# A change to a kernel

A Trainium2 kernel in raw Bass. Each change is traced through the code before it is run; then its result is given, and at the end why.

## The inputs

From the reference program:

~~~python
kernel_name = 'mk_hybrid_d1_jaxref_r8_67dea5'
~~~

The reference program's inputs, by name, type and shape:

~~~text
L0_attn_a_x: float32 [8, 512, 128]
L0_attn_a_Wi: float32 [128, 512]
L0_attn_a_bi: float32 [512]
L0_attn_a_Wx: float32 [256, 384]
L0_attn_a_bx: float32 [384]
L0_attn_a_Wdt: float32 [64, 256]
L0_attn_a_bdt: float32 [256]
L0_attn_a_A_log: float32 [256, 64]
L0_attn_a_Dp: float32 [256]
L0_attn_a_Wo: float32 [256, 128]
L0_attn_a_bo: float32 [128]
L0_attn_a_gamma: float32 [128]
L0_attn_a_beta: float32 [128]
L0_attn_b_Lambda_re: float32 [64]
L0_attn_b_Lambda_im: float32 [64]
L0_attn_b_B: float32 [64, 128, 2]
L0_attn_b_C: float32 [128, 64, 2]
L0_attn_b_D: float32 [128]
L0_attn_b_log_step: float32 [64, 1]
L0_ffn_Wg: float32 [128, 8]
L0_ffn_W1: float32 [8, 128, 256]
L0_ffn_W2: float32 [8, 128, 256]
L0_ffn_W3: float32 [8, 256, 128]
~~~

## The kernel

This version passes the check below. Parts that the changes do not touch are left out, as marked.

~~~python
from contextlib import ExitStack
import concourse.bass as bass
from concourse import mybir
ALU = mybir.AluOpType
ACT = mybir.ActivationFunctionType
F32 = mybir.dt.float32
BF16 = mybir.dt.bfloat16
I32 = mybir.dt.int32
AX_X = mybir.AxisListType.X
NB, L, D = 8, 512, 128
DI, NS = 256, 64
E, HID = 8, 256
TT = L // 128
PAIRS = DI // 2
HALF = PAIRS // 2
QUADS, PER_QUAD = 4, 16
# ... lines 17 to 20 left out
CHUNKS, PER_CHUNK = 4, 4
SUM_AT = 6
WEIGH_LAG, SUM_LAG = 3, 6
ACT_LAG, SILU_LAG, AQ_LAG = 3, 3, 2
# ... lines 25 to 36 left out
def tile_slot(m, j, step=0):
    at = silu_at(m, j) + step
    return max(0, at - PAIRS) if is_late_tile(m, j) else at
def output_slot(m, e):
    return LATE_OUTPUTS[e] if is_late_output(m, e) else silu_at(m, 2 * e) + OUTPUT_STEPS[e % 2]
# ... lines 42 to 54 stand in the diff
PE_STEPS = [
    (5, "post", "Y", "z"), (MOE_AT[1] - 2, "post", "Y", "x1T"), (MOE_AT[1], "post", "Y", "lg1"),
    (S5_AT + 6, "post", "Y", "uT"), (S5_AT + 8, "post", "H", "P1"), (S5_AT + 8, "post", "Y", "P2"),
# ... lines 58 to 65 stand in the diff
        PE_STEPS.append((tile_slot(_m, _j), _kind, _bank, f"h{_m}_{_j}"))
        PE_STEPS.append((tile_slot(_m, _j, GATED_STEPS[_j % 4]), _kind, _bank, f"g{_m}_{_j}"))
    for _e in range(E):
        PE_STEPS.append((output_slot(_m, _e), "late" if is_late_output(_m, _e) else "post", "Y", f"y{_m}_{_e}"))
PE_STEPS.sort(key=lambda s: (s[0], KINDS.index(s[1])))
SLOT = {name: slot for slot, _, _, name in PE_STEPS}
BANK = {name: bank for _, _, bank, name in PE_STEPS}
# ... lines 73 to 81 left out
    return sorted(([] if late else [(MOE_AT[m], "lg", 0)]) + [(SLOT[f"h{m}_{j}"], "h", j) for j in tiles_in(m, late)]
                  + [(SLOT[f"g{m}_{j}"], "g", j) for j in tiles_in(m, late)]
                  + [(SLOT[f"y{m}_{e}"], "y", e) for e in outputs_in(m, late)], key=lambda s: s[0])
# ... lines 85 to 88 left out
                  + ([] if late else [(MOE_AT[m] + GAP_STEP, "gap", 0)])
                  + [(SLOT[f"y{m}_{e}"] + WEIGH_LAG + n, "y", 2 * e + n) for e in outputs_in(m, late) for n in range(2)],
                  key=lambda s: s[0])
# ... lines 92 to 98 stand in the diff
    def before(self, name):
        bank = BANK[name]
        return self.begin(bank) + [s[3] for s in PE_STEPS if s[2] == bank and self.on[s[1]]].index(name)
# ... lines 102 to 108 left out
def known(n, below):
    return isinstance(n, int) and n < below
def weave(pair, tasks):
    todo = [[t, next(t, None)] for t in tasks]
    for slot in range(PAIRS if pair else 0):
        pair(slot)
        for t in todo:
            while t[1] is not None and t[1] <= slot:
                t[1] = next(t[0], None)
    while any(t[1] is not None for t in todo):
        t = min((t for t in todo if t[1] is not None), key=lambda t: t[1])
        t[1] = next(t[0], None)
def hybrid_kernel(nc, x, Wi, bi, Wx, bx, Wdt, bdt, A_log, Dp, Wo, bo, gamma, beta, Lre, Lim, SB, SC, SD, log_step,
                  Wg, W1, W2, W3, c_ident, c_sel, c_wsum, c_rev, u_rows, out):
    d_rows = nc.dram_tensor("d_rows", (NB, DI, L), F32, kind="Internal").ap()
    b_rows = nc.dram_tensor("b_rows", (NB, NS, L), F32, kind="Internal").ap()
    with ExitStack() as ctx:
        def sb(name, shape, dt=F32):
            return ctx.enter_context(nc.sbuf_tensor(name, shape, dt))
        def sem(name):
            return ctx.enter_context(nc.semaphore(name))
        wi = sb("wi", [128, 2 * DI]); wx = sb("wx", [128, 2, 2 * NS + DI])
        wdt = sb("wdt", [NS, DI]); wo = sb("wo", [128, 2, D]); wg = sb("wg", [128, E])
        w1 = sb("w1", [128, E, HID]); w2 = sb("w2", [128, E, HID]); w3 = sb("w3", [128, E, 2, D])
# ... lines 133 to 141 stand in the diff
        cosT = sb("cosT", [128, L]); sinT = sb("sinT", [128, L]); rT = sb("rT", [128, L]); sdt = sb("sdt", [128, 1])
        xnew = sb("xnew", [128, TT, D]); xn = sb("xn", [128, TT, D]); xnT = sb("xnT", [128, L])
        th = sb("th", [128, 2, L]); vh = sb("vh", [128, 2, L]); spa, du, dl = th, th, vh
        xs = sb("xs", [128, 2, L]); sres = sb("sres", [128, 2, L])
        steps_and_b = sb("steps_and_b", [128, L]); cm = sb("cm", [128, 2, L])
        dr = sb("dr", [128, 2, QUADS, L]); ur = sb("ur", [128, 2, QUADS, L]); br = sb("br", [128, PER_QUAD, L])
        cg = sb("cg", [128, 2, L]); xd = sb("xd", [128, 2, L]); resa = sb("resa", [128, TT, D])
# ... lines 149 to 155 stand in the diff
        sbt, sct = z[0:NS, 0:2, :].rearrange("p a c -> p (a c)").rearrange("p (h j) -> p h j", j=2), z[:, 2, :].rearrange("p (n j) -> p n j", j=2)
        bb, cc = nrm[0:NS, :, :], x1[:, 0:2, :].rearrange("p j (c n) -> p j c n", c=2)
        zt = [tq[:, 0, :], tq[:, 1, :], sq[:, 0, :], sq[:, 1, :]]
        yT = zt[2]
        banks = {n: ctx.enter_context(nc.psum_tensor("bank" + n, [128, 512], F32)) for n in "HGY"}
        da = [ctx.enter_context(nc.psum_tensor(f"da{j}", [128, 2, 512], F32)) for j in range(D_RING)]
# ... lines 162 to 170 stand in the diff
        b_in = [sem(f"b_in{c}") for c in range(CHUNKS)]
        decay_ready = sem("decay_ready"); product_ready = sem("product_ready")
# ... lines 173 to 183 stand in the diff
        def turns(pre_a, scan, post, late, first=()):
            weave(None, [pre_a(Turn(-1, True, False, False, 0, 0, 0))] + list(first))
            scan(Turn(0, True, False, False, 1, 0, 0))
# ... lines 187 to 193 left out
        def tasks_of(t, pre_a, post, late):
            return ([late(t)] if t.late else []) + ([post(t)] if t.post else []) + ([pre_a(t)] if t.pre else [])
        @block.sync
        def _(sp):
            def load(signal, dst, src):
                sp.dma_start(dst, src).then_inc(signal, 16)
# ... lines 200 to 216 left out
            def store_b(t):
                i = t.b + 1
                sp.wait_ge(drained[BANK["stepsB"]], t.before("stepsB") + 1)
                sp.dma_start(b_rows[i], steps_and_b[NS:2 * NS, :]).then_inc(b_stored, 16)
            def rows_of(rows_, i, half):
                return rows_[i, 128 * half:128 * half + 128, :]
            def store_steps(t, half):
                i = t.b + 1
                sp.wait_ge(drained[BANK[f"dt{half}"]], t.before(f"dt{half}") + 1)
                sp.dma_start(rows_of(d_rows, i, half).rearrange("(i q) t -> q i t", q=QUADS), dl[:, half, :]).then_inc(steps_stored[half], 16)
            def store_inputs(t, half):
                i = t.b + 1
                sp.wait_ge(inputs_ready, 2 * i + half + 1)
                sp.dma_start(rows_of(u_rows, i, half).rearrange("(i q) t -> q i t", q=QUADS), du[:, half, :]).then_inc(inputs_stored[half], 16)
            def spread_rows(rows_, i, half, dst, landed):
                src = rows_of(rows_, i, half).rearrange("(i q) t -> i (q t)", q=QUADS)
                sp.dma_start(dst[:, half, :, :].rearrange("p q t -> p (q t)"), src.unsqueeze(1).to_broadcast([32, QUADS, QUADS * L])).then_inc(landed[half], 16)
            def load_steps(i, half):
                sp.wait_ge(steps_stored[half], 16 * i + 16)
# ... lines 236 to 238 left out
            def load_inputs(i, half):
                sp.wait_ge(inputs_stored[half], 16 * i + 16)
# ... lines 241 to 243 left out
            def load_b(i, chunk):
# ... lines 245 to 247 left out
                src = b_rows[i].rearrange("(j n) t -> j (n t)", j=QUADS)[:, PER_CHUNK * chunk * L:PER_CHUNK * (chunk + 1) * L]
                sp.dma_start(br[:, PER_CHUNK * chunk:PER_CHUNK * (chunk + 1), :].rearrange("p n t -> p (n t)"),
                             src.unsqueeze(0).to_broadcast([32, QUADS, PER_CHUNK * L])).then_inc(b_in[chunk], 16)
            def pre_a(t):
                i = t.b + 1
                first = known(t.b, 0)
                if not first:
                    yield PRE_AT - 14
                    sp.wait_ge(normed[0], 4 * i)
                    sp.dma_start(xnew[:, :, :], x[i].rearrange("(a p) c -> p a c", p=128)).then_inc(x_in, 16)
# ... lines 258 to 280 left out
            def post(t):
                c = t.b - 1
                yield 0
                if not known(c, 1):
                    sp.wait_ge(moments_ready[4], 4 * c)
                sp.dma_start(x1[:, :, :], x[c].rearrange("(a p) c -> p a c", p=128)).then_inc(residual_in, 16)
            def late(t):
                c = t.b - 2
                yield SLOT["y2_7"] + 8
                sp.wait_ge(added, 2 * E * (c + 1))
                sp.dma_start(out[c].rearrange("(a p) c -> p a c", p=128), x2[:, :, :]).then_inc(x_out, 16)
            def scan(t):
                def pair(k):
# ... lines 294 to 299 left out
            sp.wait_ge(x_out, 16 * NB)
        @block.tensor
        def _(pe):
            def claim(t, name):
                pe.wait_ge(drained[BANK[name]], t.before(name))
                return banks[BANK[name]]
            def is_filled(t, name, ins):
                ins.then_inc(filled[BANK[name]], 1)
# ... lines 308 to 312 left out
            for n in "HGY":
                pe.sem_inc(filled[n], 1)
            pe.wait_ge(first_loads, 16 * FIRST_LOADS)
            def setup():
                yield SETUP_ROWS_AT
                pe.wait_ge(loads, 16 * PROJECTION_LOADS)
                pe.wait_ge(ones_ready, 1)
                nc.tensor.matmul(ys[:, 0:3 * D], ones1, rows[:, :, :].rearrange("a n c -> a (n c)"),
                                 start=True, stop=True).then_inc(rows_spread, 1)
            def diagonal_setup():
                yield MATRICES_AT
                pe.wait_ge(late_loads, 16 * LATE_LOADS)
                pe.wait_ge(matrices_ready, 1)
# ... lines 326 to 330 left out
            def pre_a(t):
                i = t.b + 1
                yield SLOT["xnT"]
                pe.wait_ge(normed[0], 4 * i + 4)
                turn_tiles(t, "xnT", lambda a: xn[:, a, :])
                for m in range(4):
                    yield SLOT[f"in{m}"]
                    p = claim(t, f"in{m}")
                    if m == 0:
                        pe.wait_ge(drained[BANK["xnT"]], t.before("xnT") + 1)
                    is_filled(t, f"in{m}", nc.tensor.matmul(p[:, :], wi[:, m * 128:(m + 1) * 128], xnT[:, :],
                                                            start=True, stop=True))
                for name, lhs in (("stepsB", lambda k: wx[:, k, 0:2 * NS]), ("C0", lambda k: wx[:, k, 2 * NS:2 * NS + 128]),
                                  ("C1", lambda k: wx[:, k, 2 * NS + 128:2 * NS + 256])):
                    yield SLOT[name]
                    p = claim(t, name)
                    if name == "stepsB":
                        for m in range(2):
                            pe.wait_ge(drained[BANK[f"in{m}"]], t.before(f"in{m}") + 1)
                    for k in range(2):
                        ins = nc.tensor.matmul(p[:, :], lhs(k), xs[:, k, :], start=(k == 0), stop=(k == 1))
                    is_filled(t, name, ins)
                for m in range(2):
                    yield SLOT[f"dt{m}"]
                    p = claim(t, f"dt{m}")
                    if m == 0:
                        pe.wait_ge(drained[BANK["stepsB"]], t.before("stepsB") + 1)
                    is_filled(t, f"dt{m}", nc.tensor.matmul(p[:, :], wdt[:, m * 128:(m + 1) * 128], steps_and_b[0:NS, :],
                                                            start=True, stop=True))
            def moe(t, m, is_late):
                c = t.b - 1
                lnk = {1: 2, 2: 4}[m]
                if not is_late:
                    yield SLOT[f"x{2 * m - 1}T"]
                    if m == 1:
                        pe.wait_ge(expert_loads, 16 * EXPERT_LOADS)
                    pe.wait_ge(normed[lnk], 4 * c + 4)
                    turn_tiles(t, f"x{2 * m - 1}T", lambda a: nrm[:, a, :])
                for slot, name, n in moe_pe(m, is_late):
# ... lines 370 to 380 left out
                    else:
                        p = claim(t, f"y{m}_{n}")
                        if is_late and not is_late_tile(m, 2 * n + 1):
# ... lines 384 to 391 stand in the diff
                                                       w3[:, n, k, :], start=(k == 0), stop=(k == 1))
                        is_filled(t, f"y{m}_{n}", ins)
            def post(t):
# ... lines 395 to 397 left out
                pe.wait_ge(direct_ready, 2 * c + 2)
# ... lines 399 to 410 left out
                pe.wait_ge(normed[3], 4 * c + 4)
                turn_tiles(t, "uT", lambda a: nrm[:, a, :])
                yield SLOT["P1"]
                for k, name in enumerate(("P1", "P2")):
                    p = claim(t, name)
                    if k == 0:
                        pe.wait_ge(drained[BANK["uT"]], t.before("uT") + 1)
# ... lines 418 to 422 left out
                pe.wait_ge(drained[BANK["P2"]], t.before("P2") + 1)
                is_filled(t, "s5", nc.tensor.matmul(p[:, :], mc[:, 1, :], zt[1], start=False, stop=True))
                yield SLOT["s5t"]
                pe.wait_ge(drained[BANK["s5"]], t.before("s5") + 1)
# ... lines 427 to 430 left out
            def scan(t):
                def sum_states(group):
                    n, half = group % PER_QUAD, group // PER_QUAD
                    pe.wait_ge(scanned, PAIRS * t.b + 4 * group + 4)
                    if n == 0:
                        if known(32 * t.b + group, 1):
                            pe.wait_ge(setup_done, 1)
# ... lines 438 to 443 left out
                def pair(k):
# ... lines 445 to 453 left out
        def _(act):
            A = nc.scalar.activation
            def got(t, name):
                act.wait_ge(filled[BANK[name]], t.before(name) + 1)
                return banks[BANK[name]]
            def copy_out(t, name, dst, src=None, func=ACT.Copy, **kw):
                p = got(t, name)
                A(dst, p[:, :] if src is None else src(p), func, **kw).then_inc(drained[BANK[name]], 1)
# ... lines 462 to 488 stand in the diff
                i = t.b + 1
                yield from normalize(0, i, LN_AT[0], xnew, xn)
# ... lines 491 to 520 stand in the diff
                act.wait_ge(abs_ready, 2 * i + 2)
                A(spa[:, :, :], spa[:, :, :], ACT.Exp, scale=-1.0).then_inc(exp_ready, 1)
# ... lines 523 to 528 stand in the diff
                    yield SLOT[f"x{2 * m - 1}T"] + ACT_LAG
                    copy_out(t, f"x{2 * m - 1}T", nT[:, :])
                w0 = 3 * E * (2 * c + m - 1)
                a0 = E * (2 * c + m - 1)
# ... lines 533 to 543 stand in the diff
                        if e == 0 and n == 0:
                            act.wait_ge(drained[BANK[f"lg{m}"]], t.before(f"lg{m}") + 1)
                        if n == 0 and not (e == 0 and known(a0, 1)):
                            act.wait_ge(added, a0 + e)
                        for a in range(2 * n, 2 * n + 2):
                            ins = A(yk[:, a, :], p[:, a * 128:(a + 1) * 128], ACT.Copy, scale=rt[:, 0, a, e:e + 1])
                            if a < TT - 1:
                                ins.then_inc(weighted, 1)
                        if n == 1:
# ... lines 553 to 560 stand in the diff
                copy_out(t, "uT", nT[:, :])
                yield from normalize(4, c, LN_AT[4], x2, nrm)
                yield from moe(t, 2, False)
            def late(t):
                yield from moe(t, 2, True)
            def skips(t):
                b = t.b
                for half in range(2):
                    yield GATES_AT + 3 * half
                    if half == 0 and t.post:
                        act.wait_ge(filled[BANK["z"]], t.before("z") + 1)
                    A(xd[:, half, :], xs[:, half, :], ACT.Copy, scale=dps_[:, half:half + 1]).then_inc(skip_ready, 1)
            def scan(t):
                def pair(k):
                    half, n, q = tile_of(k)
                    duo = k // 2
                    if k == 0 and known(t.b, 1):
                        act.wait_ge(setup_done, 1)
# ... lines 579 to 582 left out
                    A(da[duo % D_RING][:, k % 2, 1:L], dr[:, half, q, 1:L], ACT.Exp,
                      scale=nega[:, QUADS * half + q, n:n + 1]).then_inc(decay_ready, 1)
                weave(pair, [skips(t)] + tasks_of(t, pre_a, post, late))
            turns(pre_a, scan, post, late, [setup(), diagonal_setup()])
# ... lines 587 to 612 stand in the diff
                        for m in range(4):
                            pool.wait_ge(drained[BANK[f"in{m}"]], t.before(f"in{m}") + 1)
                    pool.wait_ge(drained[BANK[f"dt{half}"]], t.before(f"dt{half}") + 1)
                    G.tensor_tensor(du[:, half, :], dl[:, half, :], xs[:, half, :], ALU.mult).then_inc(inputs_ready, 1)
            def expert_sums(t, m, is_late):
                c = t.b - 2 if is_late else t.b - 1
                total = (x1, x2)[m - 1]
                for e in outputs_in(m, is_late):
                    yield SLOT[f"y{m}_{e}"] + SUM_LAG
                    pool.wait_ge(weighted, 3 * (E * (2 * c + m - 1) + e + 1))
                    pool.wait_ge(drained["Y"], t.before(f"y{m}_{e}") + 1)
                    if e > 0:
                        pool.wait_ge(added, E * (2 * c + m - 1) + e)
# ... lines 626 to 632 stand in the diff
                pool.wait_ge(normed[1], 4 * c + 4)
                G.tensor_tensor(nrm[:, :, :], nrm[:, :, :], bcs[:, 1:2, :].to_broadcast([128, TT, D]), ALU.mult).then_inc(scaled_ready, 1)
# ... lines 635 to 644 stand in the diff
            def gates(t):
                b = t.b
                for half in range(2):
                    yield GATES_AT + 3 + 3 * half
                    if half == 0:
                        if not known(b, 1):
                            pool.wait_ge(ys_taken, 2 * b)
                        pool.wait_ge(c_ready, b + 1)
                    G.tensor_tensor(cg[:, half, :], cm[:, half, :], sres[:, half, :], ALU.mult).then_inc(gate_ready, 1)
                    yield GATES_AT + 4 + 3 * half
                    pool.wait_ge(skip_ready, 2 * b + half + 1)
                    G.tensor_tensor(xd[:, half, :], xd[:, half, :], sres[:, half, :], ALU.mult).then_inc(direct_ready, 1)
                yield RES_AT
                if t.post:
                    pool.wait_ge(x1_ready, b)
                pool.wait_ge(normed[0], 4 * b + 4)
                G.tensor_tensor(resa[:, :, :], xn[:, :, :], bcs[:, 0:1, :].to_broadcast([128, TT, D]), ALU.add).then_inc(res_ready, 1)
            def scan(t):
                def pair(k):
# ... lines 664 to 667 left out
                    if k == 0 and known(t.b, 1):
                        pool.wait_ge(setup_done, 1)
# ... lines 670 to 672 left out
                        pool.wait_ge(b_in[n // PER_CHUNK], 16 * t.b + 16)
                    freed = before_in_ring(duo, W_RING)
                    if not known(DUOS * t.b + freed, 0):
# ... lines 676 to 682 stand in the diff
            V = nc.vector
            step = [0]
            def got(t, name):
                v.wait_ge(filled[BANK[name]], t.before(name) + 1)
                return banks[BANK[name]]
            def drain(name, ins):
                ins.then_inc(drained[BANK[name]], 1)
            def link(ins):
                step[0] += 1
                ins.then_inc(setup_chain, 1)
            def settle():
                v.wait_ge(setup_chain, step[0])
            def chain(ins):
# ... lines 696 to 713 stand in the diff
                v.wait_ge(setup_a, 1)
                chain(V.tensor_scalar(nega[:, :, :], al[:, :, :], -1.0, None, ALU.mult))
                v.wait_ge(rows_spread, 1)
                chain(V.tensor_copy(bcs[:, :, :].rearrange("p n c -> p (n c)"), ys[:, 0:3 * D]))
# ... lines 718 to 730 stand in the diff
                chain(V.scalar_tensor_tensor(S(8), S(10), -6.28125, S(8), ALU.mult, ALU.add))
                chain(V.scalar_tensor_tensor(S(8), S(10), -(2 * PI - 6.28125), S(8), ALU.mult, ALU.add))
                chain(V.tensor_scalar(S(4), S(8), 0.5, None, ALU.mult))
# ... lines 734 to 736 left out
                v.sem_inc(angles_ready, 1)
                yield SETUP_AT
                v.wait_ge(diagonal_a, 4)
# ... lines 740 to 772 left out
                link(V.scalar_tensor_tensor(bb[:, 1, :], sbt[:, :, 1], fr, bb[:, 2, :], ALU.mult, ALU.add))
                settle()
                link(V.tensor_copy(bb[:, 2, :], bb[:, 1, :]))
# ... lines 776 to 781 stand in the diff
                n, c_next, s_next = 1, S(21), S(20)
                while n < L:
                    one, two = rT[:, 0:n], tq[:, 0, 0:n]
# ... lines 785 to 800 left out
                v.sem_inc(drained["Y"], 1)
            def moments(k, i, at, src):
                yield at
                for a in range(TT):
                    ins = V.bn_stats(bst[:, k, a, :], src[:, a, :]).then_inc(stats_ready[k], 1)
# ... lines 806 to 830 stand in the diff
            def take_sums(b, half, t, at):
                yield at
                v.wait_ge(summed, PAIRS // 4 * b + HALF // 4 * (half + 1))
                v.wait_ge(gate_ready, 2 * b + half + 1)
                if half == 0 and t.post:
                    v.wait_ge(filled[BANK["z"]], t.before("z") + 1)
                V.tensor_tensor(y3[:, half, :], ys[:, :], cg[:, half, :], ALU.mult).then_inc(ys_taken, 1)
            def routing(t, m):
                c = t.b - 1
# ... lines 840 to 846 stand in the diff
                    v.wait_ge(routed, r0 + done[0])
                def R(n):
                    if n in (1, 3, 5):
                        return rt[:, n, :, :]
                    return p[:, TT * E * (n + 1):TT * E * (n + 2)].rearrange("p (a e) -> p a e", e=E)
                largest = [rc[:, 0, :], p[:, 256:256 + TT], rc[:, 1, :]]
                spread = lambda ap: ap.unsqueeze(2).to_broadcast([128, TT, E])
                revb = rev[:, :].unsqueeze(1).to_broadcast([128, TT, E])
                logits = p[:, 0:TT * E].rearrange("p (a e) -> p a e", e=E)
                src = logits
                for n in range(2):
# ... lines 858 to 862 left out
                    link(V.tensor_tensor(R(1 + n), R(0), spread(largest[2]), ALU.is_equal))
                    if n == 0:
                        link(V.scalar_tensor_tensor(R(3), R(1), LOWEST, logits, ALU.mult, ALU.add))
# ... lines 866 to 879 stand in the diff
                    yield slot
                    p = got(t, f"g{m}_{n}")
                    v.wait_ge(drained[BANK[f"h{m}_{n}"]], t.before(f"h{m}_{n}") + 1)
                    if is_late and not is_late_output(m, n // 2 - 2):
                        v.wait_ge(filled["Y"], t.begin("Y"))
                    elif n >= 4:
                        v.wait_ge(filled["Y"], t.before(f"y{m}_{n // 2 - 2}") + 1)
                    drain(f"g{m}_{n}", V.tensor_tensor(aq[:, n % 4, :], zt[n % 4], p[:, :], ALU.mult))
            def post(t):
# ... lines 889 to 893 left out
                drain("z", V.tensor_tensor(z[:, :, :].rearrange("p a c -> p (a c)"), p[:, :],
                                           resa[:, :, :].rearrange("p a c -> p (a c)"), ALU.add))
                v.wait_ge(drained[BANK["z"]], t.before("z") + 1)
# ... lines 897 to 903 left out
                v.wait_ge(added, E * (2 * c + 1))
# ... lines 905 to 907 left out
                drain("P1", V.tensor_tensor(zt[2], p1[:, :], cosT[:, :], ALU.mult))
                V.tensor_tensor(p2[:, :], p2[:, :], sinT[:, :], ALU.mult).then_inc(sin_ready, 1)
                yield SLOT["P1"] + 2
                v.wait_ge(drained[BANK["P1"]], t.before("P1") + 1)
                v.wait_ge(sin_ready, c + 1)
                V.tensor_tensor(p2[:, :], zt[2], p2[:, :], ALU.add).then_inc(turned_ready, 1)
                yield SLOT["P1"] + 3
                v.wait_ge(turned_ready, c + 1)
                V.tensor_tensor_scan(p2[:, :], rT[:, :], p2[:, :], 0.0, ALU.mult, ALU.add).then_inc(diagonal_scanned, 1)
# ... lines 917 to 920 left out
                drain("P2", V.tensor_tensor(zt[1], p2[:, :], sinT[:, :], ALU.mult))
                yield SLOT["s5"] + 1
                p = got(t, "s5")
                drain("s5", V.scalar_tensor_tensor(yT[:, :], nT[:, :], sdt[:, 0:1], p[:, :], ALU.mult, ALU.add))
                yield SLOT["s5t"] + 1
                p = got(t, "s5t")
                if not known(c, 1):
                    v.wait_ge(x_out, 16 * c)
                drain("s5t", V.tensor_tensor(flat(x2), flat(x1), p[:, :], ALU.add))
                v.wait_ge(drained[BANK["s5t"]], t.before("s5t") + 1)
# ... lines 931 to 934 left out
            def scan(t):
                def pair(k):
# ... lines 937 to 942 left out
                    V.tensor_tensor_scan(h[:, duo % H_RING, k % 2, :], da[duo % D_RING][:, k % 2, :], w[:, duo % W_RING, k % 2, :],
                                         0.0, ALU.mult, ALU.add).then_inc(scanned, 1)
# ... lines 945 to 974 left out
~~~

## The check

Each version is built for the chip and then run in the instruction-level simulator with its race detector on. The run must end, and the outputs must be finite and agree with the reference within bounds. A version can fail by a data race, a semaphore race, a deadlock, NaN or inf, wrong values, a read of memory that it has not written, or a refusal by the build. The simulator fills memory that was never written with NaN and refuses most reads of bytes that still belong to an earlier tile.

## Change 1, to the kernel above

~~~diff
--- before.py
+++ after.py
@@ -42,13 +42,15 @@
 S5_AT = output_slot(1, E - 1) + SUM_LAG - 3
 GATES_AT, RES_AT = 44, 54
 PRE_AT = 70
-SETUP_AT = PRE_AT + 32
+GATES_IN_AT = 2
 SETUP_ROWS_AT = PRE_AT + 9
-MATRICES_AT = SETUP_AT + 6
-SCALE_AT = 52
+SETUP_AT = PRE_AT + 10
+MATRICES_AT = PRE_AT + 12
+TURN_AT = PRE_AT + 18
 LN_AT = [PRE_AT - 6, 7, 16, S5_AT, MOE_AT[2] - 8]
-RSTD_LAG, NORM_LAG = 6, 6
-ROUTE = 14
+RSTD_LAG, SHIFT_LAG, NORM_LAG, RESIDUAL_LAG = 5, 3, 7, 6
+ROUTE, LAST_ROUTE = 15, 14
+DECAYS, GATES = "natural_log_exp_and_others", "silu_and_others"
 FIRST_LOADS, PROJECTION_LOADS, LATE_LOADS, EXPERT_LOADS = 6, 13, 12, 3
 GAP_STEP = 7
 KINDS = ("late", "post", "pre")
@@ -58,8 +60,8 @@
     (S5_AT + 15, "post", "H", "s5"), (S5_AT + 18, "post", "Y", "s5t"),
     (MOE_AT[2] - 2, "post", "Y", "x3T"), (MOE_AT[2], "post", "Y", "lg2"),
 ] + [(PRE_AT + _n, "pre", _b, _name) for _n, _b, _name in (
-    (0, "H", "xnT"), (2, "G", "in0"), (3, "H", "in1"), (7, "G", "in2"), (8, "H", "in3"), (11, "G", "stepsB"),
-    (13, "G", "C0"), (15, "H", "C1"), (16, "G", "dt0"), (24, "H", "dt1"))]
+    (0, "H", "xnT"), (GATES_IN_AT, "G", "in0"), (GATES_IN_AT, "H", "in1"), (GATES_IN_AT, "G", "in2"), (GATES_IN_AT, "H", "in3"),
+    (6, "G", "stepsB"), (8, "H", "dt0"), (9, "G", "dt1"), (14, "G", "C0"), (17, "G", "C1"))]
 for _m in MOE_AT:
     for _j in range(2 * E):
         _kind, _bank = "late" if is_late_tile(_m, _j) else "post", "HG"[_j % 2]
@@ -92,7 +94,7 @@
 class Turn:
     def __init__(self, b, pre, post, late, pres, posts, lates):
         self.b, self.on, self.done = b, {"pre": pre, "post": post, "late": late}, {"pre": pres, "post": posts, "late": lates}
-        self.pre, self.post, self.late = pre, post, late
+        self.pre, self.post, self.late, self.scans = pre, post, late, 0 <= b < NB
     def begin(self, bank):
         kinds = [s[1] for s in PE_STEPS if s[2] == bank]
         return 1 + sum((self.done[kind] * kinds.count(kind) for kind in KINDS[1:]), self.done["late"] * kinds.count("late"))
@@ -133,9 +135,9 @@
         ident = sb("ident", [128, 128])
         wsum = sb("wsum", [128, 32])
         rev = sb("rev", [128, E])
-        hbi = sb("hbi", [128, 4]); bxs = sb("bxs", [128, 1]); bxc = sb("bxc", [128, 2])
+        bis = sb("bis", [128, 4]); bxs = sb("bxs", [128, 1]); bxc = sb("bxc", [128, 2])
         bdts = sb("bdts", [128, 2]); dps_ = sb("dps_", [128, 2]); bcs = sb("bcs", [128, 3, D])
-        one_col = sb("one_col", [128, 1]); mhalf = sb("mhalf", [128, TT]); minus = sb("minus", [128, TT]); eps = sb("eps", [128, TT])
+        one_col = sb("one_col", [128, 1]); eps = sb("eps", [128, 1])
         al = sb("al", [128, 2 * QUADS, PER_QUAD]); nega = al
         s5p = sb("s5p", [128, 3]); s5w = sb("s5w", [128, 32]); s5i = sb("s5i", [128, 1], I32)
         mb = sb("mb", [128, 2, 128]); mc = sb("mc", [128, 2, 128])
@@ -149,7 +151,7 @@
         w = sb("w", [128, W_RING, 2, L]); h = sb("h", [128, H_RING, 2, L])
         y3 = sb("y3", [128, 2, L])
         z = sb("z", [128, TT, D]); x1 = sb("x1", [128, TT, D]); x2 = sb("x2", [128, TT, D]); nrm = sb("nrm", [128, TT, D]); nT = sb("nT", [128, L])
-        bst = sb("bst", [128, 5, TT, 6]); bag = sb("bag", [128, 5, TT, 2]); var = sb("var", [128, 5, TT]); rs = sb("rs", [128, 5, TT]); nm = sb("nm", [128, 5, TT])
+        bst = sb("bst", [128, 5, TT, 6]); bag = sb("bag", [128, 5, TT, 2]); rs = sb("rs", [128, 5, TT]); nm = sb("nm", [128, 5, TT])
         yk = sb("yk", [128, TT, D]); rt = sb("rt", [128, 6, TT, E]); rc = sb("rc", [128, 4, TT])
         tq = sb("tq", [128, 2, L]); sq = sb("sq", [128, 2, L]); aq = sb("aq", [128, 4, L])
         rows, ones1 = aq[0:1, 0, 0:3 * D].rearrange("a (n c) -> a n c", n=3), aq[0:1, 1, 0:128]
@@ -162,9 +164,9 @@
         ys = ctx.enter_context(nc.psum_tensor("ys", [128, 512], F32))
         filled = {n: sem("filled" + n) for n in "HGY"}
         drained = {n: sem("drained" + n) for n in "HGY"}
-        first_loads = sem("first_loads"); loads = sem("loads"); late_loads = sem("late_loads"); expert_loads = sem("expert_loads"); halved = sem("halved"); x_in = sem("x_in"); residual_in = sem("residual_in"); x_out = sem("x_out")
-        ones_ready = sem("ones_ready"); angles_ready = sem("angles_ready"); matrices_ready = sem("matrices_ready")
-        setup_done = sem("setup_done"); outputs_scaled = sem("outputs_scaled"); setup_chain = sem("setup_chain"); rows_spread = sem("rows_spread")
+        first_loads = sem("first_loads"); loads = sem("loads"); late_loads = sem("late_loads"); expert_loads = sem("expert_loads"); x_in = sem("x_in"); residual_in = sem("residual_in"); x_out = sem("x_out")
+        ones_ready = sem("ones_ready"); rates_ready = sem("rates_ready"); angles_ready = sem("angles_ready"); matrices_ready = sem("matrices_ready")
+        setup_done = sem("setup_done"); setup_chain = sem("setup_chain"); rows_spread = sem("rows_spread")
         matrices_turned = sem("matrices_turned"); setup_a = sem("setup_a"); diagonal_a = sem("diagonal_a")
         steps_stored = [sem("steps_stored0"), sem("steps_stored1")]; inputs_stored = [sem("inputs_stored0"), sem("inputs_stored1")]; b_stored = sem("b_stored")
         delta_in = [sem("delta_in0"), sem("delta_in1")]; input_in = [sem("input_in0"), sem("input_in1")]
@@ -173,11 +175,11 @@
         scanned = sem("scanned"); summed = sem("summed"); ys_taken = sem("ys_taken")
         gate_ready = sem("gate_ready"); skip_ready = sem("skip_ready"); direct_ready = sem("direct_ready"); c_ready = sem("c_ready"); res_ready = sem("res_ready")
         stats_ready = [sem(f"stats_ready{k}") for k in range(5)]; moments_ready = [sem(f"moments_ready{k}") for k in range(5)]
-        rstd_ready = [sem(f"rstd_ready{k}") for k in range(5)]; normed = [sem(f"normed{k}") for k in range(5)]
-        tanh_ready = sem("tanh_ready"); biased_ready = sem("biased_ready"); abs_ready = sem("abs_ready"); relu_ready = sem("relu_ready"); exp_ready = sem("exp_ready"); log_ready = sem("log_ready")
+        rstd_ready = [sem(f"rstd_ready{k}") for k in range(5)]; shift_ready = [sem(f"shift_ready{k}") for k in range(5)]; normed = [sem(f"normed{k}") for k in range(5)]
+        abs_ready = sem("abs_ready"); relu_ready = sem("relu_ready"); exp_ready = sem("exp_ready"); log_ready = sem("log_ready")
         inputs_ready = sem("inputs_ready")
         scaled_ready = sem("scaled_ready"); x1_ready = sem("x1_ready"); shifted_ready = sem("shifted_ready")
-        gap_ready = sem("gap_ready"); gap_tanh_ready = sem("gap_tanh_ready"); routed = sem("routed")
+        gap_ready = sem("gap_ready"); gap_weight_ready = sem("gap_weight_ready"); routed = sem("routed")
         weighted = sem("weighted"); added = sem("added")
         sin_ready = sem("sin_ready"); turned_ready = sem("turned_ready"); diagonal_scanned = sem("diagonal_scanned"); real_ready = sem("real_ready")
         block = ctx.enter_context(nc.Block())
@@ -384,8 +386,6 @@
                             pe.wait_ge(drained["G"], t.begin("G"))
                         else:
                             pe.wait_ge(drained["G"], t.before(f"g{m}_{2 * n + 1}") + 1)
-                        if n == 0:
-                            pe.wait_ge(outputs_scaled, QUADS)
                         for a in range(TT):
                             for k in range(2):
                                 ins = nc.tensor.matmul(p[:, a * 128:(a + 1) * 128], aq[:, (2 * n + k) % 4, a * 128:(a + 1) * 128],
@@ -462,27 +462,37 @@
             def load_columns(signal, dst, src, at, n):
                 for m in range(n):
                     act.dma_start(dst[:, m:m + 1], src[at + 128 * m:at + 128 * (m + 1)].rearrange("(p a) -> p a", a=1)).then_inc(signal, 16)
-            load_columns(first_loads, hbi, bi, 0, 4)
+            load_columns(first_loads, bis, bi, 0, 4)
             load_columns(loads, bxs, bx, 0, 1)
             load_columns(loads, bxc, bx, 2 * NS, 2)
             load_columns(loads, bdts, bdt, 0, 2)
             load_columns(loads, dps_, Dp, 0, 2)
+            act.preload_act_table_set(DECAYS)
             def setup():
-                yield SETUP_ROWS_AT
+                yield PRE_AT + 1
                 act.wait_ge(loads, 16 * PROJECTION_LOADS)
                 A(al[:, :, :], al[:, :, :], ACT.Exp).then_inc(setup_a, 1)
             def diagonal_setup():
-                yield PRE_AT + 1
+                yield PRE_AT + 4
                 act.wait_ge(late_loads, 16 * LATE_LOADS)
                 A(s5w[:, 0:1], s5p[:, 2:3], ACT.Exp).then_inc(diagonal_a, 1)
-                yield SETUP_AT - 2
+                act.wait_ge(rates_ready, 1)
+                A(s5w[:, 3:4], s5w[:, 2:3], ACT.Exp).then_inc(diagonal_a, 1)
+                yield SLOT["in0"] + SILU_LAG
                 act.wait_ge(angles_ready, 1)
-                A(s5w[:, 3:4], s5w[:, 2:3], ACT.Exp).then_inc(diagonal_a, 1)
                 A(s5w[:, 6:7], s5w[:, 4:5], ACT.Sin).then_inc(diagonal_a, 1)
                 A(s5w[:, 7:8], s5w[:, 5:6], ACT.Sin).then_inc(diagonal_a, 1)
-            def normalize(k, i, at, src, dst):
-                yield at + NORM_LAG + (2 if k == 2 else 0)
-                act.wait_ge(rstd_ready[k], 4 * i + 4)
+                act.preload_act_table_set(DECAYS)
+            def normalize(k, i, at, src, dst, reload=False):
+                yield at + RSTD_LAG
+                if reload:
+                    act.preload_act_table_set(DECAYS)
+                act.wait_ge(moments_ready[k], 4 * i + 4)
+                A(rs[:, k, :], bag[:, k, :, 1], ACT.Ln, bias=eps[:, 0:1]).then_inc(rstd_ready[k], 1)
+                act.wait_ge(rstd_ready[k], 2 * i + 1)
+                A(rs[:, k, :], rs[:, k, :], ACT.Exp, scale=-0.5).then_inc(rstd_ready[k], 1)
+                yield at + NORM_LAG + (1 if k == 2 else 0)
+                act.wait_ge(shift_ready[k], i + 1)
                 for a in range(TT):
                     A(dst[:, a, :], src[:, a, :], ACT.Identity, bias=nm[:, k, a:a + 1], scale=rs[:, k, a:a + 1]).then_inc(normed[k], 1)
             def pre_a(t):
@@ -491,30 +501,29 @@
                 yield SLOT["xnT"] + ACT_LAG
                 copy_out(t, "xnT", xnT[:, :])
                 if known(i, 1):
-                    act.wait_ge(halved, 1)
+                    act.wait_ge(first_loads, 16 * FIRST_LOADS)
                 for m in range(4):
-                    yield SLOT[f"in{m}"] + ACT_LAG
+                    yield SLOT[f"in{m}"] + SILU_LAG
+                    if m == 0:
+                        act.preload_act_table_set(GATES)
+                        if not known(i, 1):
+                            act.wait_ge(gate_ready, 2 * i)
+                            act.wait_ge(direct_ready, 2 * i)
                     p = got(t, f"in{m}")
-                    if m >= 2:
-                        act.wait_ge(drained[BANK[f"in{m - 2}"]], t.before(f"in{m - 2}") + 1)
-                    elif not known(i, 1):
-                        act.wait_ge(steps_stored[m], 16 * i)
-                        act.wait_ge(inputs_stored[m], 16 * i)
-                    A(th[:, m % 2, :], p[:, :], ACT.Tanh, bias=hbi[:, m:m + 1], scale=0.5).then_inc(tanh_ready, 1)
-                    A(p[:, :], p[:, :], ACT.Identity, bias=hbi[:, m:m + 1], scale=0.5).then_inc(biased_ready, 1)
+                    dst = xs[:, m, :] if m < 2 else sres[:, m - 2, :]
+                    A(dst, p[:, :], ACT.Silu, bias=bis[:, m:m + 1]).then_inc(drained[BANK[f"in{m}"]], 1)
+                if not known(i, 1):
+                    act.preload_act_table_set(DECAYS)
                 yield SLOT["stepsB"] + ACT_LAG
                 if not known(i, 1):
                     act.wait_ge(b_stored, 16 * i)
                 copy_out(t, "stepsB", steps_and_b[:, :], None, ACT.Identity, bias=bxs[:, 0:1])
                 for m in range(2):
-                    yield SLOT[f"C{m}"] + ACT_LAG
-                    if m == 0 and not known(i, 1):
-                        act.wait_ge(gate_ready, 2 * i)
-                    copy_out(t, f"C{m}", cm[:, m, :], None, ACT.Identity, bias=bxc[:, m:m + 1])
-                for m in range(2):
                     yield SLOT[f"dt{m}"] + ACT_LAG
                     p = got(t, f"dt{m}")
-                    act.wait_ge(drained[BANK[f"in{m + 2}"]], t.before(f"in{m + 2}") + 1)
+                    if not known(i, 1):
+                        act.wait_ge(steps_stored[m], 16 * i)
+                        act.wait_ge(inputs_stored[m], 16 * i)
                     A(spa[:, m, :], p[:, :], ACT.Abs, bias=bdts[:, m:m + 1]).then_inc(abs_ready, 1)
                     A(p[:, :], p[:, :], ACT.Relu, bias=bdts[:, m:m + 1]).then_inc(relu_ready, 1)
                 yield SLOT["dt1"] + ACT_LAG + 1
@@ -523,6 +532,11 @@
                 yield SLOT["dt1"] + ACT_LAG + 2
                 act.wait_ge(exp_ready, i + 1)
                 A(spa[:, :, :], spa[:, :, :], ACT.Ln, bias=one_col[:, 0:1]).then_inc(log_ready, 1)
+                for m in range(2):
+                    yield SLOT[f"C{m}"] + ACT_LAG
+                    if m == 0 and not known(i, 1):
+                        act.wait_ge(gate_ready, 2 * i)
+                    copy_out(t, f"C{m}", cm[:, m, :], None, ACT.Identity, bias=bxc[:, m:m + 1])
             def moe(t, m, is_late):
                 c = t.b - 2 if is_late else t.b - 1
                 if not is_late:
@@ -533,11 +547,18 @@
                 for slot, name, j in moe_act(m, is_late):
                     yield slot
                     if name == "h":
+                        if j % 4 == 0 and t.scans:
+                            act.preload_act_table_set(GATES)
                         p = got(t, f"h{m}_{j}")
                         A(zt[j % 4], p[:, :], ACT.Silu).then_inc(drained[BANK[f"h{m}_{j}"]], 1)
+                        if j % 4 == 3 and (t.scans or m == 1 and j == 2 * E - 1):
+                            act.preload_act_table_set(DECAYS)
                     elif name == "gap":
                         act.wait_ge(gap_ready, 2 * c + m)
-                        A(rc[:, 2, :], rc[:, 3, :], ACT.Tanh, scale=0.5).then_inc(gap_tanh_ready, 1)
+                        if t.scans:
+                            A(rc[:, 2, :], rc[:, 3, :], ACT.Exp).then_inc(gap_weight_ready, 1)
+                        else:
+                            A(rc[:, 2, :], rc[:, 3, :], ACT.Tanh, scale=0.5).then_inc(gap_weight_ready, 1)
                     else:
                         e, n = j // 2, j % 2
                         p = got(t, f"y{m}_{e}")
@@ -553,8 +574,8 @@
                             ins.then_inc(drained[BANK[f"y{m}_{e}"]], 1)
             def post(t):
                 c = t.b - 1
-                yield from normalize(1, c, LN_AT[1], z, nrm)
-                yield from normalize(2, c, LN_AT[2], x1, nrm)
+                yield from normalize(1, c, LN_AT[1], z, nrm, not t.scans)
+                yield from normalize(2, c, LN_AT[2], x1, nrm, not t.scans)
                 yield from moe(t, 1, False)
                 yield from normalize(3, c, LN_AT[3], x1, nrm)
                 yield SLOT["uT"] + ACT_LAG
@@ -587,26 +608,8 @@
         @block.gpsimd
         def _(pool):
             G = nc.gpsimd
-            def rstd(k, i, at):
-                yield at
-                pool.wait_ge(moments_ready[k], 4 * i + 4)
-                G.tensor_tensor(var[:, k, :], bag[:, k, :, 1], eps[:, :], ALU.add).then_inc(rstd_ready[k], 1)
-                pool.wait_ge(rstd_ready[k], 4 * i + 1)
-                G.tensor_tensor(rs[:, k, :], var[:, k, :], mhalf[:, :], ALU.pow).then_inc(rstd_ready[k], 1)
-                pool.wait_ge(rstd_ready[k], 4 * i + 2)
-                G.tensor_tensor(nm[:, k, :], bag[:, k, :, 0], rs[:, k, :], ALU.mult).then_inc(rstd_ready[k], 1)
-                pool.wait_ge(rstd_ready[k], 4 * i + 3)
-                G.tensor_tensor(nm[:, k, :], nm[:, k, :], minus[:, :], ALU.mult).then_inc(rstd_ready[k], 1)
-            def scale_outputs():
-                for n in range(QUADS):
-                    yield SCALE_AT + 3 * n
-                    if n == 0:
-                        pool.wait_ge(expert_loads, 16 * EXPERT_LOADS)
-                    part = w3[:, 2 * n:2 * n + 2, :, :].rearrange("p e k c -> p (e k c)")
-                    G.tensor_scalar(part, part, 0.5, None, ALU.mult).then_inc(outputs_scaled, 1)
             def pre_a(t):
                 i = t.b + 1
-                yield from rstd(0, i, LN_AT[0] + RSTD_LAG)
                 for half in range(2):
                     yield SLOT["dt1"] + 12 + half
                     if half == 0:
@@ -626,7 +629,7 @@
                     G.tensor_tensor(total[:, :, :], total[:, :, :], yk[:, :, :], ALU.add).then_inc(added, 1)
             def post(t):
                 c = t.b - 1
-                yield from rstd(1, c, LN_AT[1] + RSTD_LAG)
+                yield LN_AT[1] + RESIDUAL_LAG
                 pool.wait_ge(residual_in, 16 * c + 16)
                 G.tensor_tensor(x1[:, :, :], x1[:, :, :], bcs[:, 2:3, :].to_broadcast([128, TT, D]), ALU.add).then_inc(shifted_ready, 1)
                 yield LN_AT[1] + NORM_LAG + 4
@@ -635,10 +638,7 @@
                 pool.wait_ge(scaled_ready, c + 1)
                 pool.wait_ge(shifted_ready, c + 1)
                 G.tensor_tensor(x1[:, :, :], nrm[:, :, :], x1[:, :, :], ALU.add).then_inc(x1_ready, 1)
-                yield from rstd(2, c, LN_AT[2] + RSTD_LAG)
                 yield from expert_sums(t, 1, False)
-                yield from rstd(3, c, LN_AT[3] + RSTD_LAG)
-                yield from rstd(4, c, LN_AT[4] + RSTD_LAG)
                 yield from expert_sums(t, 2, False)
             def late(t):
                 yield from expert_sums(t, 2, True)
@@ -676,7 +676,7 @@
                         pool.wait_ge(scanned, PAIRS * t.b + 2 * freed + 2)
                     G.tensor_tensor(w[:, duo % W_RING, :, :], ur[:, half, q:q + 2, :],
                                             br[:, n:n + 1, :].to_broadcast([128, 2, L]), ALU.mult).then_inc(product_ready, 1)
-                weave(pair, [gates(t)] + ([scale_outputs()] if known(t.b, 1) else []) + tasks_of(t, pre_a, post, late))
+                weave(pair, [gates(t)] + tasks_of(t, pre_a, post, late))
             turns(pre_a, scan, post, late)
         @block.vector
         def _(v):
@@ -696,18 +696,14 @@
                 link(ins)
                 settle()
             chain(V.memset(one_col[:, :], 1.0))
-            chain(V.memset(mhalf[:, :], -0.5))
-            chain(V.memset(minus[:, :], -1.0))
             chain(V.memset(eps[:, :], EPS))
             chain(V.memset(ones1, 1.0))
             v.sem_inc(ones_ready, 1)
             for n in "HG":
                 v.sem_inc(drained[n], 1)
-            v.wait_ge(first_loads, 16 * FIRST_LOADS)
-            chain(V.tensor_scalar(hbi[:, :], hbi[:, :], 0.5, None, ALU.mult))
-            v.sem_inc(halved, 1)
             def setup():
-                yield SETUP_ROWS_AT + 1
+                yield SETUP_ROWS_AT
+                v.wait_ge(first_loads, 16 * FIRST_LOADS)
                 for j in range(D_RING):
                     chain(V.memset(da[j][:, :, 0:1], 0.0))
                 chain(V.tensor_reduce(wsum[:, :], ident[:, :].rearrange("p (i j) -> p i j", j=QUADS), AX_X, ALU.add))
@@ -718,13 +714,13 @@
                 v.sem_inc(setup_done, 1)
             def diagonal_setup():
                 S = lambda n: s5w[:, n:n + 1]
-                yield PRE_AT + 2
+                yield PRE_AT + 4
                 v.wait_ge(late_loads, 16 * LATE_LOADS)
                 v.wait_ge(diagonal_a, 1)
                 chain(V.tensor_scalar(S(1), s5p[:, 0:1], -1e-4, None, ALU.min))
                 chain(V.tensor_tensor(S(2), S(1), S(0), ALU.mult))
+                v.sem_inc(rates_ready, 1)
                 chain(V.tensor_tensor(S(8), s5p[:, 1:2], S(0), ALU.mult))
-                yield PRE_AT + 3
                 chain(V.tensor_scalar(S(9), S(8), 1.0 / (2 * PI), None, ALU.mult))
                 chain(V.tensor_copy(s5i[:, :], S(9)))
                 chain(V.tensor_copy(S(10), s5i[:, :]))
@@ -776,6 +772,7 @@
                 link(V.tensor_scalar(bb[:, 3, :], bb[:, 0, :], -1.0, None, ALU.mult))
                 settle()
                 v.sem_inc(matrices_ready, 1)
+                yield TURN_AT
                 link(V.memset(cosT[:, 0:1], 1.0))
                 link(V.memset(sinT[:, 0:1], 0.0))
                 settle()
@@ -806,25 +803,20 @@
                 v.wait_ge(stats_ready[k], 4 * i + 4)
                 for a in range(TT):
                     ins = V.bn_aggr(bag[:, k, a, :], bst[:, k, a, :]).then_inc(moments_ready[k], 1)
+                yield at + SHIFT_LAG
+                v.wait_ge(rstd_ready[k], 2 * i + 2)
+                V.scalar_tensor_tensor(nm[:, k, :], bag[:, k, :, 0], -1.0, rs[:, k, :], ALU.mult, ALU.mult).then_inc(shift_ready[k], 1)
             def pre_a(t):
                 i = t.b + 1
                 yield LN_AT[0]
                 v.wait_ge(x_in, 16 * i + 16)
                 yield from moments(0, i, LN_AT[0], xnew)
-                for m in range(4):
-                    yield SLOT[f"in{m}"] + 3
-                    if m == 0 and not known(i, 1):
-                        v.wait_ge(gate_ready, 2 * i)
-                        v.wait_ge(direct_ready, 2 * i)
-                    v.wait_ge(tanh_ready, 4 * i + m + 1)
-                    v.wait_ge(biased_ready, 4 * i + m + 1)
-                    dst = xs[:, m, :] if m < 2 else sres[:, m - 2, :]
-                    drain(f"in{m}", V.scalar_tensor_tensor(dst, th[:, m % 2, :], 1.0, banks[BANK[f"in{m}"]][:, :], ALU.add, ALU.mult))
                 for m in range(2):
-                    yield SLOT["dt1"] + 6 + m
+                    yield SLOT["dt1"] + 3 + m
                     v.wait_ge(relu_ready, 2 * i + m + 1)
                     v.wait_ge(log_ready, i + 1)
                     drain(f"dt{m}", V.tensor_tensor(dl[:, m, :], spa[:, m, :], banks[BANK[f"dt{m}"]][:, :], ALU.add))
+                yield SLOT["C1"] + 2
                 for m in range(2):
                     v.wait_ge(drained[BANK[f"C{m}"]], t.before(f"C{m}") + 1)
                 v.sem_inc(c_ready, 1)
@@ -840,7 +832,8 @@
                 yield SLOT[f"lg{m}"] + 1
                 p = got(t, f"lg{m}")
                 done = [0]
-                r0 = ROUTE * (2 * c + m - 1)
+                route = ROUTE if t.scans else LAST_ROUTE
+                r0 = ROUTE * 2 * c + route * (m - 1)
                 def link(ins):
                     done[0] += 1
                     ins.then_inc(routed, 1)
@@ -866,14 +859,18 @@
                         src = R(3)
                         yield SLOT[f"lg{m}"] + 2
                 V.tensor_tensor(rc[:, 3, :], largest[1], largest[0], ALU.subtract).then_inc(gap_ready, 1)
-                link(V.tensor_tensor(R(4), R(2), R(1), ALU.subtract))
-                link(V.tensor_tensor(R(5), R(2), R(1), ALU.add))
+                link(V.tensor_tensor(R(5), R(1), R(2), ALU.subtract))
                 yield SLOT[f"lg{m}"] + 5
-                v.wait_ge(gap_tanh_ready, 2 * c + m)
-                link(V.tensor_tensor(R(4), R(4), spread(rc[:, 2, :]), ALU.mult))
-                drain(f"lg{m}", V.tensor_tensor(rt[:, 0, :, :], R(4), R(5), ALU.add))
+                v.wait_ge(gap_weight_ready, 2 * c + m)
+                if t.scans:
+                    link(V.tensor_scalar(rc[:, 2, :], rc[:, 2, :], 1.0, None, ALU.add))
+                    link(V.reciprocal(rc[:, 2, :], rc[:, 2, :]))
+                else:
+                    link(V.tensor_scalar(rc[:, 2, :], rc[:, 2, :], -0.5, 0.5, ALU.mult, ALU.add))
+                link(V.tensor_tensor(R(5), R(5), spread(rc[:, 2, :]), ALU.mult))
+                drain(f"lg{m}", V.tensor_tensor(rt[:, 0, :, :], R(5), R(2), ALU.add))
                 v.wait_ge(drained[BANK[f"lg{m}"]], t.before(f"lg{m}") + 1)
-                assert done[0] == ROUTE, done[0]
+                assert done[0] == route, done[0]
             def moe_tiles(t, m, is_late):
                 c = t.b - 2 if is_late else t.b - 1
                 for slot, n in moe_v(m, is_late):
~~~

### Trace

1. Hunks in order.
 - Constants: new slots for setup and turning, RSTD/SHIFT/NORM lags, ROUTE 15 and LAST_ROUTE 14, two table-set names.
 - PE_STEPS: in0..in3 all at slot 72 (G, H, G, H), stepsB 76 G, dt0 78 H, dt1 79 G, C0 84 G, C1 87 G.
 - `Turn.scans` is added.
 - SBUF: hbi becomes bis; mhalf, minus and var go; eps is [128,1].
 - Semaphores: halved, outputs_scaled, tanh_ready, biased_ready, gap_tanh_ready go; rates_ready, shift_ready, gap_weight_ready come.
 - PE drops its outputs_scaled wait.
 - ACT: table preloads, earlier setup, Ln/Exp for rstd, direct Silu into xs/sres, C copies after Ln, Exp or Tanh for the gap.
 - Pool: rstd and scale_outputs removed.
 - V: setup order, nm, dt drains and c_ready earlier, routing weights.

2. Arithmetic of the projection. Before: (tanh(u/2)+1)·(u/2) with u = p + bi. Now `A(dst, p[:, :], ACT.Silu, bias=bis[:, m:m + 1])` gives silu(p + bi), the same value. `bis` is loaded by four DMAs on first_loads, and ACT waits `first_loads, 16 * FIRST_LOADS` for i = 0. Nothing halves it now. Closed.

3. Arithmetic of routing. gap = second − first, at most 0. Scanning turns: exp(gap), plus 1, reciprocal gives w = 1/(1+exp(gap)). R5 = (R1−R2)·w, then + R2: the first expert gets w, the second 1−w. The old form gave 2w and 2(1−w), and w3 was halved; both factors disappear together. Last turn: −0.5·tanh(gap/2)+0.5 = w. R(5) is in rt (SBUF) and R(2) in PSUM, so each tensor_tensor has at most one PSUM input. Closed.

4. Count of `routed`. The old 14 links contained three after the gap (R4, R5, mult), so 11 earlier. Now 11+R5+add+reciprocal+mult = 15; the last turn has 11+3 = 14. For c=7, `r0 = ROUTE * 2 * c + route * (m - 1)` is 210, then 224. Turns for c=0..6 leave 7·30 = 210. The assert also agrees. The wait sequence holds.

5. rstd chain. ACT: waits moments_ready 4i+4, Ln with eps (+1), waits 2i+1, Exp (+1). V: waits 2i+2, `scalar_tensor_tensor(nm...)` = −mean·rstd, increments shift_ready; ACT waits i+1. rstd_ready has one incrementer. eps is written by a settled V memset before any bn_aggr, so moments_ready carries it. exp(−0.5·ln(var+eps)) is right. WAR on nm: V's new write follows rstd_ready from an Exp queued on ACT behind the earlier Identity reads; the Trainium skill (PSUM page) states that ScalarE's queue is strict FIFO. bag is rewritten by V only after V itself passed the rstd_ready wait of the former item. Closed.

6. Can V's wait at slot at+3 for ACT at slot at+5 form a cycle? PSUM has eight banks: H, G, Y, ys take four, and each da takes two, so D_RING is at most 2. For at=64, ACT must pass pair 69, duo 34, which needs duo 32 scanned, pairs 64 and 65. V, at slot 67, is past them if its pair loop is not more than a slot or two behind; the loop's ring lines are left out. For at=7, ACT pair 12 is duo 6, needing pair 8, of duo 4; V stands at slot 10. The printed part closes.

7. Pre-turn, in slot order. ACT: rstd 69, setup 71, Identity 71, xnT copy 73, diagonal 74, Silu four times at 75, Sins at 75, stepsB 79, Abs/Relu 81 and 82, Exp 83, Ln 84. V: moments 64, nm 67, diagonal 74, setup 79, matrices 80, dt 82 and 83, turning 88, c_ready 89. ACT's diagonal waits rates_ready, which V raises after diagonal_a 1; Exp makes 2, angles_ready lets the Sins make 4, and V waits 4 at slot 80. V's setup at 79 waits setup_a (ACT 71) and rows_spread (PE 79). PE reaches that after dt1, which needs stepsB drained by ACT 79, with no V step behind it. PE matrices at 82 follow V's 80. No cycle.

8. Banks. PE at 72: in0 claims G, in1 H, in2 waits for in0's drain by ACT at 75. Before 75 ACT needs pair 75, duo 37, hence duo 35 scanned (pairs 70, 71). V's h ring then needs sums PE issued earlier; H_RING is left out. In a slot, late and post come before pre on every queue, so their PE work up to 72 is already issued. G afterwards: stepsB (ACT), dt1 (V), C0, C1 (ACT), each claim waiting for the preceding drain, so the mixed incrementers of `drained` remain ordered.

9. dt drains: V at slot 82 waits log_ready, issued by ACT at 84. ACT pair 84, duo 42, needs pair 80, of duo 40; V has passed it. H is held from 78 until this drain. A post tile on H claimed at 79 to 81, and needed by V or ACT before that, would lock. MOE_AT and silu_at are left out; this remains an open possibility, not a finding. c_ready at 89 waits for ACT's C1 copy at 90: pair 90, duo 45, needs pair 86, of duo 43, already scanned.

10. th and vh. Abs writes spa = th after `steps_stored[m], 16 * i` and `inputs_stored[m], 16 * i`, so the old du is stored. V writes dl = vh after log_ready, which follows both steps_stored waits on ACT. Pool writes du after the dt drains, hence after V read spa.

11. xs is now written by ACT without inputs_stored. Readers of the old xs: Pool du, ACT xd, PE stepsB/C. ACT had waited for filled stepsB, C0 and C1; direct_ready 2i covers xd. Pool du half 1: ACT at pair 75 has waited scanned for duo 35, V waited its product, and Pool made that from ur half 1, loaded after inputs_stored[1], which followed du. sres and cm are held by direct_ready and gate_ready.

12. Pool's removed waits. Did rstd(0) protect xn, which resa reads at slot 54? ACT overwrites xn at 71 after da pair 71 (duo 35), needing duo 33 scanned and its Pool product. That product is issued behind resa unless Pool's lead exceeds several duos. Pool cores work their own partitions in order, and its semaphore covers all eight. Did rstd(4) order x2's add after V's s5t? `weighted` comes from ACT after normalize(4), which waited moments_ready[4]. rstd(2) likewise for x1. PE keeps the expert_loads wait for w3.

13. Tables. Trainium skill, ScalarE page: natural_log_exp_and_others holds exp and ln, cheap functions are in every set, and a back-end pass loads before any activation that needs one. Tanh and Sin are thus served. It does not list silu_and_others; the name has the same form. `0 <= b < NB` is plain Python if b is an int; `turns` gets no engine, which fits unrolled Python, though its loop lines are left out.

14. Weighing. Formulas, counts and WAR orders all close. The riskiest new access is the Silu write to xs, closed by `act.wait_ge(direct_ready, 2 * i)` and the scanned chain. The remaining danger is a lock over bank H between 78 and 84, unseen in printed lines. The forecast is a pass.

Verdict before the run: it passes the check (chance of passing: 75 in 100).

### Result

The version deadlocked.

~~~text
DeadlockException: Deadlock detected!
simulate(): machine quiescent with 31 timeline(s) still parked — deadlock:
  core 0 I-11002: parked on SemWait { wait: SyncWait { sync_type: semaphore, id: 172, ant_name: Some("relu_ready"), wait_mode: sem_ge_imm, wait_value: Some(1), wait_reg: None }, receive_overhead_ns: 11 }
  core 0 I-424: parked on SemWait { wait: SyncWait { sync_type: semaphore, id: 104, ant_name: Some("drainedG"), wait_mode: sem_ge_imm, wait_value: Some(5), wait_reg: None }, receive_overhead_ns: 29 }
  core 0 I-4811: parked on SemWait { wait: SyncWait { sync_type: semaphore, id: 100, ant_name: Some("filledH"), wait_mode: sem_ge_imm, wait_value: Some(5), wait_reg: None }, receive_overhead_ns: 8 }
[cut]
~~~

## Trying a fix

No step found this; steps 7 to 9 assume that dt0 and dt1 reach PE before C0. The message, which is cut, names three waits. `drainedG` 5 is PE's `claim(t, "C0")`: G begins at 1, and in0, in2, stepsB and dt1 stand before C0. `filledH` 5 is ACT's `got(t, "dt0")`, and `relu_ready` 1 is V's drain of dt0. The change moved dt0 and dt1 to slots 78 and 79 and C0 and C1 to 84 and 87. PE's generator still issues stepsB, C0, C1 and only then dt0, dt1. So C0 waits for dt1's drain, which lies behind it in PE's own queue; ACT gets no dt0 and raises no `relu_ready`. PE must issue dt0 and dt1 between stepsB and C0, as ACT's `pre_a` already does. Mending PE keeps the new slots.

~~~diff
--- before.py
+++ after.py
@@ -353,11 +353,12 @@
                         ins = nc.tensor.matmul(p[:, :], lhs(k), xs[:, k, :], start=(k == 0), stop=(k == 1))
                     is_filled(t, name, ins)
-                for m in range(2):
-                    yield SLOT[f"dt{m}"]
-                    p = claim(t, f"dt{m}")
-                    if m == 0:
-                        pe.wait_ge(drained[BANK["stepsB"]], t.before("stepsB") + 1)
-                    is_filled(t, f"dt{m}", nc.tensor.matmul(p[:, :], wdt[:, m * 128:(m + 1) * 128], steps_and_b[0:NS, :],
-                                                            start=True, stop=True))
+                    if name == "stepsB":
+                        for m in range(2):
+                            yield SLOT[f"dt{m}"]
+                            p = claim(t, f"dt{m}")
+                            if m == 0:
+                                pe.wait_ge(drained[BANK["stepsB"]], t.before("stepsB") + 1)
+                            is_filled(t, f"dt{m}", nc.tensor.matmul(p[:, :], wdt[:, m * 128:(m + 1) * 128], steps_and_b[0:NS, :],
+                                                                    start=True, stop=True))
             def moe(t, m, is_late):
                 c = t.b - 1
~~~

PE now issues stepsB, dt0, dt1, C0, C1, the order in which `before` counts them on G and H. V can drain dt1, so `drainedG` reaches 5 before C0 needs it, and neither counts nor space change. What remains is a second fault that the lock hid: a tile on H between dt0 and its drain at slot 82, or a race in left-out lines. The printed setup order shows no further cycle, so a pass is likely. Chance of passing: 84 in 100.

The patched version passed the check.

The run confirms that issuing dt0 and dt1 between stepsB and C0 ends the lock, and that no second fault that the check sees lay behind it; the patched version was not run on a chip. The patch cures the fault and gives up no part of the change: slots, banks and waits stay. Moving C0 and C1 back before dt0 in `PE_STEPS` would match PE's old generator, but would undo the new order and would not end the lock by itself: ACT's `pre_a` copies C0 out only after it has got dt0 and dt1, while PE's claim of C1 on G, ahead of dt0, would wait for that copy.

## Why change 1 failed

The rule comes from the code: `before(name)` numbers a bank's tiles in sorted slot order, so PE must issue them in that order. Before the change, PE's generator kept it, because the offsets 11, 13, 15, 16 and 24 of stepsB, C0, C1, dt0 and dt1 rose in the order of its code. A chip would hang too (not run): the waits cannot be met, and the Trainium skill on debugging hangs lists an unsatisfiable set of semaphore waits as a cause.

The trace in hindsight. Step 7 went wrong. It listed ACT and V by slot and then said "PE reaches that after dt1", and step 8 gave G as "stepsB (ACT), dt1 (V), C0, C1". Both took the sorted slot table for PE's issue order. Step 7's "No cycle" is false, and step 8's ordered incrementers and step 14's closed counts rest on the same mistake. `weave` only advances a generator and cannot run a later block of it first, so after stepsB the next yield is 84.

Writing PE's yields in code order gives 76, 84, 87, 78, 79, a descent that shows the fault. In fact setup at 79 and the matrices at 82 run before C0 and before any dt tile.

Step 9's open worry about bank H being held from 78 is not the failure: the patched version keeps those slots and banks and passes. Its sentence that H is held from 78 is false for change 1 and rests on the same mistake: PE stops at its claim of C0 and never issues dt0.

To carry over. When a change reorders slots that also number a bank's semaphore counts, write out the yields of each engine's generator in code order and check that tiles of one bank are issued in the order in which `before` counts them.
